# A change to a kernel

A Trainium2 kernel in raw Bass. Each change is traced through the code before it is run; then its result is given, and at the end why.

## The inputs

From the reference program:

~~~python
kernel_name = 'mk_flamingo_gated_d1_seqx_r4_ca9f71'
~~~

The reference program's inputs, by name, type and shape:

~~~text
x: float32 [4, 512, 256]
ctx_512: float32 [4, 1601, 128]
g_xattn: float32 [1]
g_ffn: float32 [1]
L0_xattn_Wk: float32 [256, 256]
L0_xattn_bk: float32 [256]
L0_xattn_Wq: float32 [256, 256]
L0_xattn_bq: float32 [256]
L0_xattn_Wv: float32 [256, 256]
L0_xattn_bv: float32 [256]
L0_xattn_Wck: float32 [128, 256]
L0_xattn_bck: float32 [256]
L0_xattn_Wcq: float32 [256, 256]
L0_xattn_bcq: float32 [256]
L0_xattn_Wcv: float32 [128, 256]
L0_xattn_bcv: float32 [256]
L0_xattn_Wp: float32 [256, 256]
L0_xattn_bp: float32 [256]
L0_ffn_sg: float32 [704, 256]
L0_ffn_su: float32 [704, 256]
L0_ffn_sd: float32 [256, 704]
L0_ffn_rg: float32 [7, 704, 256]
L0_ffn_ru: float32 [7, 704, 256]
L0_ffn_rd: float32 [7, 256, 704]
L0_ffn_wr: float32 [7, 256]
L0_ffn_rb: float32 [7]
~~~

## The kernel

This version passes the check below. Parts that the changes do not touch are left out, as marked.

~~~python
from contextlib import ExitStack
import concourse.bass as bass
from concourse import mybir
F32 = mybir.dt.float32
BF16 = mybir.dt.bfloat16
ACT = mybir.ActivationFunctionType
ALU = mybir.AluOpType
AX_X = mybir.AxisListType.X
P = 128
B, T, C = 4, 512, 256
TC, CC = 1601, 128
H, D = 16, 16
NU = B * H
TT = T // P
NT = B * TT
CT = -(-TC // P)
CTAIL = TC - (CT - 1) * P
VT = TT + CT
NE, I = 8, 704
IT = -(-I // P)
ITAIL = I - (IT - 1) * P
SCALE = float(D) ** -0.5
EPS = 1e-5
LOW = -1e30
KROWS = 6 * D
MROWS = 2
VW = 32
NSEL = D + 1
CCH = [(0, 401), (401, 801), (801, 1201), (1201, 1601)]
X, Y = True, False
GROUPS = [[(X, 0, 0), (X, 1, 512)], [(X, 2, 0), (Y, 0, 512)], [(Y, 1, 0), (Y, 3, 384), (Y, 2, 512)],
          [(X, 3, 0), (X, 4, 512)], [(X, 5, 0), (X, 6, 512)], [(X, 7, 0), (X, 8, 512)],
          [(X, 9, 0), (X, 10, 512)], [(X, 11, 0), (X, 12, 512)]]
BUFFER = [0, 1, 4, 2, 0, 1, 2, 3]
NBUF = 5
NG = len(GROUPS)
BATCHES = [[(X, 0), (X, 1), (X, 2), (Y, 0)], [(X, 3), (X, 4), (X, 5), (Y, 1)],
           [(X, 6), (X, 7), (X, 8), (Y, 2)], [(X, 9), (X, 10), (X, 11), (Y, 3), (X, 12)]]
AFTER = [1, 4, 5, 7]
NPV = len(BATCHES)
FREED = [-1, -1, 0, 0, 1, 1, 2, 0]
WHERE = {(c, kt): (BUFFER[g], c0) for g, grp in enumerate(GROUPS) for c, kt, c0 in grp}
NMAX = TT * (len(CCH) + 1)
NR = 3
CPAD = CT * P
HALF = NMAX // 2
def schedule():
    base = []
    for g in range(NG):
        base += [(("score", g, i), T if c else T - kt * P) for i, (c, kt, _) in enumerate(GROUPS[g])]
        if g == 1:
            base.append((("values", -1), 2900))
        if g == 2:
            base += [(("values", 0), 2200), (("norm",), 1000)]
        if g == 5:
            base += [(("values", 1), 2200), (("rows",), 400)]
        if g == 6:
            base.append((("values", 2), 2200))
    total = sum(w for _, w in base)
    out, done, c = [], 0, 0
    for item, w in base:
        out.append(item)
        done += w
        while c < NMAX and done * NMAX >= (c + 0.7) * total:
            out.append(("max", c))
            c += 1
    return out + [("max", k) for k in range(c, NMAX)]
OUTPUTS_AT = 6
def run_steps(eng, step):
    step(0, 0, False, True, True)
    with eng.Fori(0, NU // NR - 1) as i:
        for r in range(NR):
            step(i * NR + (r + 1), (r + 1) % NR, True, True, True)
    for u in range(NR * (NU // NR - 1) + 1, NU):
        step(u, u % NR, True, u + 1 < NU, u + 2 < NU)
def width(cross, kt):
    return T if cross else T - kt * P
PE_ORDER = schedule()
def program(nc, a):
    ctx = ExitStack()
    with ctx:
        def sb(name, shape, dt=F32):
            return ctx.enter_context(nc.sbuf_tensor(name, shape, dt))
        def sem(name):
            return ctx.enter_context(nc.semaphore(name))
        q_parts = nc.dram_tensor("q_parts", (NU, 3 * D, 2 * T), BF16, kind="Internal").ap()
        k_parts = nc.dram_tensor("k_parts", (NU, 3 * D, T + TC), BF16, kind="Internal").ap()
        ps = ctx.enter_context(nc.psum_tensor("ps", [P, 7, 512], F32))
        ps7 = ctx.enter_context(nc.psum_tensor("ps7", [P, 512], F32))
# ... lines 90 to 97 left out
        big = sb("big", [P, B * TC])
        ctxT = big
        ytok = big[:, 0:NT * C].rearrange("p (t c) -> p t c", t=NT)
        identb = sb("identb", [P, P], BF16)
        maskq = sb("maskq", [P, P], BF16)
        maskk = sb("maskk", [P, P], BF16)
        consts = sb("consts", [P, 3 * P])
        ident = consts[:, 0:P]
        sel = sb("sel", [P, 2 * NSEL])
        wq = sb("wq", [P, 3, 2, C])
# ... lines 108 to 122 left out
        NB = 4
        work = sb("work", [P, 3 * 1024])
# ... lines 125 to 127 left out
        qst = sb("qst", [P, NR, 2, T], BF16)
        kst = sb("kst", [P, NR, T + CPAD], BF16)
        vst = sb("vst", [P, NR, VT, VW])
        pr = big[:, 0:NBUF * 1024].rearrange("p (b t) -> p b t", b=NBUF)
        mx = sb("mx", [P, TT, len(CCH) + 1])
        mneg = sb("mneg", [P, 2, TT])
        mparts = sb("mparts", [P, 2, TT, MROWS], BF16)
        osb = sb("osb", [P, T])
        rsum = sb("rsum", [P, TT, 2])
        yc = sb("yc", [P, TT, D])
        ys = sb("ys", [P, TT, D])
        lg, lg2, key, s1, s2, wts = [spare[:, NT * NE * i:NT * NE * (i + 1)].rearrange("p (t e) -> p t e", t=NT)
                                     for i in range(6)]
        m1 = sb("m1", [P, NT])
# ... lines 142 to 146 left out
        WUP = 2 * I
        WDN = IT * C
        def wview(par, off, n):
            o = par * (2 * WUP + WDN) + off
            return arena[:, o:o + n]
# ... lines 152 to 160 left out
        S = {n: sem(n) for n in names}
# ... lines 162 to 176 left out
        LOADED = 16 * len(weight_loads)
        pieces = []
        for b in range(B):
            pieces += [("turn", b, k) for k in range(2)]
            pieces += [("split", b, t, hf, 0, T) for t in range(3) for hf in range(2)]
            pieces += [("split", b, 3, hf, c0, c1) for hf in range(2) for c0, c1 in CCH]
            pieces += [("value", b, t) for t in range(VT)]
        split_of = {}
        for n, p in enumerate(pieces):
            if p[0] == "split":
                split_of[n] = len(split_of)
        NSPLIT = len(split_of)
        turn_end = {b: 1 + max(n for n, p in enumerate(pieces) if p[:2] == ("turn", b)) for b in range(B)}
        def scratch(b, t, hf, part, c0, c1):
            dst, at = ((q_parts, 0), (q_parts, T), (k_parts, 0), (k_parts, T))[t]
            row = part if t < 2 else 2 - part
            u0 = b * H + hf * (H // 2)
            return dst[u0:u0 + H // 2, row * D:(row + 1) * D, at + c0:at + c1]
        @block.sync
        def _(sp):
            sp.dma_start(x[:, :, :], a["x"].rearrange("(t p) c -> p t c", p=P)).then_inc(S["x_loaded"], 16)
            for dst, src in weight_loads:
                sp.dma_start(dst, src).then_inc(S["loaded"], 16)
            for n, p in enumerate(pieces):
                if p[0] != "split":
                    continue
                _, b, t, hf, c0, c1 = p
                s = split_of[n]
                sp.wait_ge(S["split_done"], s + 1)
                for part, buf in enumerate((hi, mid, lo)):
                    sp.dma_start(scratch(b, t, hf, part, c0, c1), buf[:, s % NB, 0:c1 - c0]).then_inc(scr[s % NB], 16)
            for i in range(NB):
                sp.wait_ge(scr[i], 48 * len(range(i, NSPLIT, NB)))
            def stack_loads(u, r):
                for d0, d1 in ((0, 48), (48, 80), (80, 96)):
                    n = d1 - d0
                    sp.dma_start(qst[d0:d1, r, :, :].rearrange("p i t -> p (i t)"),
                                 q_parts[bass.ds(u, 1), 0:n, :].rearrange("a r t -> (a r) t")).then_inc(stack[r], 16)
                    sp.dma_start(kst[d0:d1, r, 0:T + TC],
                                 k_parts[bass.ds(u, 1), 48 - n:48, :].rearrange("a r t -> (a r) t")).then_inc(stack[r], 16)
            sp.wait_ge(S["pool_chain"], 6)
            for r in range(NR):
                stack_loads(r, r)
            with sp.Fori(0, NU // NR - 1) as i:
                for r in range(NR):
                    sp.wait_ge(S["qk_done"], i * (NR * NG) + NG * (r + 1))
                    stack_loads(i * NR + (NR + r), r)
            sp.wait_ge(S["qk_done"], (NU - NR) * NG)
            stack_loads(NU - 1, (NU - 1) % NR)
            def expert_loads(e, par):
                sp.dma_start(wg_e[par], a["eg"][bass.ds(e, 1)].rearrange("a (k p) i -> p (a k) i", p=P)).then_inc(wload[par], 16)
                sp.dma_start(wu_e[par], a["eu"][bass.ds(e, 1)].rearrange("a (k p) i -> p (a k) i", p=P)).then_inc(wload[par], 16)
                sp.dma_start(wd_e[par][:, 0:IT - 1, :],
                             a["ed"][bass.ds(e, 1), 0:(IT - 1) * P].rearrange("a (i p) c -> p (a i) c", p=P)).then_inc(wload[par], 16)
                sp.dma_start(wd_e[par][0:ITAIL, IT - 1, :],
                             a["ed"][bass.ds(e, 1), (IT - 1) * P:I].rearrange("a p c -> (a p) c")).then_inc(wload[par], 16)
            sp.wait_ge(S["pv_done"], NU * NPV)
            expert_loads(0, 0)
            expert_loads(1, 1)
            with sp.Fori(0, NE // 2 - 1) as i:
                for par in range(2):
                    sp.wait_ge(S["down_mm"], i * 8 + 4 * (par + 1))
                    expert_loads(i * 2 + (par + 2), par)
            for t in range(NT):
                sp.wait_ge(S["x2_ready"], NT + t + 1)
                sp.dma_start(a["out"].rearrange("(t p) c -> p t c", p=P)[:, t, :], x[:, t, :]).then_inc(S["stored"], 16)
            sp.wait_ge(S["stored"], 16 * NT)
        @block.tensor
        def _(pe):
            def layer_turn(bank, b, k):
                for t in range(TT):
                    mm = pe.transpose(bank[:, t * P:(t + 1) * P], xn[:, b * TT + t, k * P:(k + 1) * P], ident)
                return mm
            pe.wait_ge(S["loaded"], LOADED)
            for n, p in enumerate(pieces):
# ... lines 252 to 269 left out
                else:
# ... lines 271 to 275 left out
                    else:
                        k0 = (t - TT) * P
                        kn = min(P, TC - k0)
                        mm = pe.matmul(bk[0:kn, 0:C], ctxT[:, b * TC + k0:b * TC + k0 + kn], wcv[:, :],
                                       start=True, stop=True)
                mm.then_inc(S["prep_mm"], 1)
            def max_piece(v, r, c):
                qt, j = divmod(c, len(CCH) + 1)
                out = ps[:, 4 + c % 2, :]
                if not (isinstance(v, int) and v == 0 and c < 2):
                    pe.wait_ge(S["max_red"], v * NMAX + (c - 1))
                if j < len(CCH):
                    c0, c1 = CCH[j]
                    mm = pe.matmul(out[:, 0:c1 - c0], qst[0:KROWS, r, 1, qt * P:(qt + 1) * P],
                                   kst[0:KROWS, r, T + c0:T + c1], start=True, stop=True)
                else:
                    n = (qt + 1) * P
                    pe.matmul(out[:, 0:n], qst[0:KROWS, r, 0, qt * P:(qt + 1) * P], kst[0:KROWS, r, 0:n],
                              start=True, stop=False)
                    mm = pe.matmul(out[:, n - P:n], identb[:, :], maskq[:, :], start=False, stop=True)
                mm.then_inc(S["max_mm"], 1)
            def score(u, r, g, i):
                cross, kt, c0 = GROUPS[g][i]
                bk = ps[:, 2 * (g % 2) + c0 // 512, :]
                o0 = c0 % 512
                w = width(cross, kt)
                if cross:
                    mm = pe.matmul(bk[:, 0:w], kst[0:KROWS + MROWS, r, T + kt * P:T + (kt + 1) * P],
                                   qst[0:KROWS + MROWS, r, 1, :], start=True, stop=True)
                else:
                    pe.matmul(bk[:, o0:o0 + w], kst[0:KROWS + MROWS, r, kt * P:(kt + 1) * P],
                              qst[0:KROWS + MROWS, r, 0, kt * P:T], start=True, stop=False)
                    mm = pe.matmul(bk[:, o0:o0 + P], identb[:, :], maskk[:, :], start=False, stop=True)
                if i == len(GROUPS[g]) - 1:
                    mm.then_inc(S["qk_done"], 1)
            def values(u, r, i):
                pe.wait_ge(S["exp_done"], u * NG + (AFTER[i] + 1))
                for cross, kt in BATCHES[i]:
                    buf, c0 = WHERE[cross, kt]
                    o0 = 0 if cross else kt * P
                    kn = CTAIL if cross and kt == CT - 1 else P
                    tiles = [(kt % 3 if cross else 3, o0, T)]
                    if cross and kt == CT - 1:
                        tiles = [(q, q * 172, min(T, (q + 1) * 172)) for q in range(3)]
                    for q, a0, a1 in tiles:
                        mm = pe.matmul(ps[32 * q:32 * q + VW, 6, a0:a1], vst[0:kn, r, TT + kt if cross else kt, :],
                                       pr[0:kn, buf, c0 + a0 - o0:c0 + a1 - o0],
                                       start=(kt < 3 if cross else kt == 0),
                                       stop=(kt == CT - 1 if cross else kt == TT - 1), skip_group_check=True)
                mm.then_inc(S["pv_done"], 1)
            def max_rows(v):
                pe.wait_ge(S["m_split"], v + 1)
                for i in range(2):
                    for t in range(TT):
                        r = 64 + 32 * i
                        mm = pe.matmul(ps7[r:r + MROWS, t * P:(t + 1) * P], mparts[:, i, t, :], identb[:, :],
                                       start=True, stop=True)
                mm.then_inc(S["rows_tr"], 1)
            def step(u, r, prev, nxt, nxt2):
                for item in PE_ORDER:
                    if item[0] == "score":
                        g = item[1]
                        if item[2] == 0:
                            if g == 0:
                                pe.wait_ge(S["rows_ready"], u * 2 + 2)
                            if prev or g >= 2:
                                pe.wait_ge(S["exp_done"], u * NG + (g - 1))
                        score(u, r, g, item[2])
                    elif item[0] == "values":
                        if item[1] < 0:
                            if prev:
                                values(u - 1, (r - 1) % NR, NPV - 1)
                            continue
                        if item[1] == 0:
                            pe.wait_ge(S["v_ready"], u + 1)
                            if prev:
                                pe.wait_ge(S["o_evac"], u)
                        values(u, r, item[1])
                    elif item[0] == "norm" and prev:
                        norm(u)
                    elif item[0] == "rows" and nxt:
                        if prev:
                            pe.wait_ge(S["y_parts"], u * 2)
                        max_rows(u + 1)
                    elif item[0] == "max":
                        c = item[1]
                        if c < HALF and nxt:
                            max_piece(u + 1, (r + 1) % NR, c + HALF)
                        elif c >= HALF and nxt2:
                            if c == HALF:
                                r2 = (r + 2) % NR
                                pe.wait_ge(stack[r2], (u + 2 - r2) * 32 + 96)
                            max_piece(u + 2, (r + 2) % NR, c - HALF)
            def norm(u):
                for t in range(TT):
                    mm = pe.matmul(ps7[:, t * 2 * NSEL:(t + 1) * 2 * NSEL], osb[:, t * P:(t + 1) * P], sel[:, :],
                                   start=True, stop=True)
                mm.then_inc(S["norm_mm"], 1)
            pe.wait_ge(S["prep_freed"], len(pieces))
            pe.wait_ge(S["pool_chain"], 6)
            pe.wait_ge(S["setup_done"], 1)
# ... lines 377 to 381 left out
                max_piece(1, 1, c)
            max_rows(0)
            run_steps(pe, step)
            values(NU - 1, (NU - 1) % NR, NPV - 1)
            pe.wait_ge(S["o_evac"], NU)
            pe.wait_ge(S["y_parts"], 2 * (NU - 1))
            norm(NU)
            pe.wait_ge(S["y_tokens"], B)
            for n in range(8):
# ... lines 391 to 394 left out
                for t in range(TT):
                    mm = pe.transpose(bk[:, t * P:(t + 1) * P], ytok[:, b * TT + t, k * P:(k + 1) * P], ident)
                mm.then_inc(S["tail_mm"], 1)
            for t in range(NT):
                bk = ps[:, 4 + t % 2, 0:C]
                pe.wait_ge(S["tail_freed"], 8 if t < 2 else 8 + t - 1)
                for k in range(2):
                    mm = pe.matmul(bk, xnT[:, k, t * P:(t + 1) * P], wp[:, k, :], start=(k == 0), stop=(k == 1))
                mm.then_inc(S["tail_mm"], 1)
            pe.wait_ge(S["ln_done"], 2 * NT)
            for n in range(8):
                b, k = divmod(n, 2)
                if n >= 4:
                    pe.wait_ge(S["tail_freed"], 8 + NT + n - 3)
                layer_turn(ps[:, n % 4, :], b, k).then_inc(S["tail_mm"], 1)
            pe.wait_ge(S["tail_freed"], 16 + NT)
            for t in range(NT):
                for k in range(2):
                    mm = pe.matmul(ps7[:, t * NE:t * NE + NE - 1], xnT[:, k, t * P:(t + 1) * P], wr[:, k, :],
                                   start=(k == 0), stop=(k == 1))
            mm.then_inc(S["logits_mm"], 1)
            def expert(e, par, first):
                pe.wait_ge(wload[par], (e - par) * 32 + 64)
# ... lines 418 to 444 left out
        def _(act):
            act.wait_ge(S["std_ready"], 1)
            act.activation(sd[:, :], sd[:, :], ACT.Sqrt).then_inc(S["sqrt_done"], 1)
            for n, p in enumerate(pieces):
                if p[0] != "split":
                    continue
                _, b, t, hf, c0, c1 = p
                s = split_of[n]
                act.wait_ge(S["prep_mm"], n + 1)
                if s >= NB:
                    act.wait_ge(scr[s % NB], 48 * (s // NB))
                act.activation(hi[:, s % NB, 0:c1 - c0], ps[:, n % 7, 0:c1 - c0], ACT.Identity,
                               bias=bqk[:, t, hf:hf + 1]).then_inc(S["hi_done"], 1)
            def rows(v, r):
                act.wait_ge(S["rows_tr"], v + 1)
                for i in range(2):
                    p0 = 64 + 32 * i
                    act.activation(qst[KROWS:KROWS + MROWS, r, i, :], ps7[p0:p0 + MROWS, :], ACT.Copy
                                   ).then_inc(S["rows_ready"], 1)
            def sums_out(u):
                act.wait_ge(S["pv_done"], u * NPV)
                act.activation(osb[:, :], ps[:, 6, :], ACT.Copy).then_inc(S["o_evac"], 1)
            def step(u, r, prev, nxt, nxt2):
                for g in range(NG):
                    act.wait_ge(S["qk_done"], u * NG + (g + 1))
                    if prev or FREED[g] > 0:
                        act.wait_ge(S["pv_done"], u * NPV + FREED[g])
                    n = sum(width(c, kt) for c, kt, _ in GROUPS[g])
                    act.activation(pr[:, BUFFER[g], 0:n],
                                   ps[:, 2 * (g % 2):2 * (g % 2) + 2, :].rearrange("p b n -> p (b n)")[:, 0:n],
                                   ACT.Exp, scale=SCALE).then_inc(S["exp_done"], 1)
                    if g == 1 and prev:
                        sums_out(u)
                    if g == 5 and nxt:
                        rows(u + 1, (r + 1) % NR)
            rows(0, 0)
            run_steps(act, step)
            sums_out(NU)
            act.activation(tg[:, :], gates[:, :], ACT.Tanh).then_inc(S["tanh_done"], 1)
            act.wait_ge(S["std_ready"], 2)
            act.activation(sd[:, :], sd[:, :], ACT.Sqrt).then_inc(S["sqrt_done"], 1)
            act.wait_ge(S["gap_ready"], 1)
            act.activation(e2[:, :], e2[:, :], ACT.Exp).then_inc(S["exp2_done"], 1)
            def expert(e, first):
                for k0 in range(B * IT):
                    m = ITAIL if k0 % IT == IT - 1 else P
                    act.wait_ge(S["up_mm"], e * (B * IT) + (k0 + 1))
                    if not (first and k0 < 2):
                        act.wait_ge(S["h_done"], e * (B * IT) + (k0 - 1))
                    act.activation(sg[0:m, k0 % 2, :], ps[0:m, 2 * (k0 % 2), :], ACT.Silu).then_inc(S["silu_done"], 1)
            expert(0, True)
            with act.Fori(1, NE) as e:
                expert(e, False)
        @block.gpsimd
        def _(pool):
            pool.memset(v_all[:, :, VT - 1, :], 0.0).then_inc(S["pool_chain"], 1)
            pool.wait_ge(S["pool_chain"], 1)
            pool.memset(vst[:, :, :, D + 1:VW], 0.0).then_inc(S["pool_chain"], 1)
            pool.wait_ge(S["pool_chain"], 2)
            pool.memset(vst[:, :, :, D:D + 1], 1.0).then_inc(S["pool_chain"], 1)
            pool.wait_ge(S["pool_chain"], 3)
            pool.memset(kst[0:KROWS, :, T + TC:T + CPAD], 0.0).then_inc(S["pool_chain"], 1)
            pool.wait_ge(S["pool_chain"], 4)
            pool.memset(kst[KROWS:KROWS + MROWS, :, 0:T + TC], 1.0).then_inc(S["pool_chain"], 1)
            pool.wait_ge(S["pool_chain"], 5)
            pool.memset(kst[KROWS:KROWS + MROWS, :, T + TC:T + CPAD], 0.0).then_inc(S["pool_chain"], 1)
            pool.wait_ge(S["pool_chain"], 6)
            for n, p in enumerate(pieces):
                if p[0] != "split":
                    continue
                _, b, t, hf, c0, c1 = p
                s = split_of[n]
                w = c1 - c0
                pool.wait_ge(S["prep_freed"], n + 1)
                if s >= NB:
                    pool.wait_ge(scr[s % NB], 48 * (s // NB))
                if s:
                    pool.wait_ge(S["split_done"], s)
                pool.tensor_copy(mid[:, s % NB, 0:w], res[:, s % NB, 0:w]).then_inc(S["mid_done"], 1)
                pool.wait_ge(S["mid_done"], s + 1)
                pool.tensor_tensor(lo[:, s % NB, 0:w], res[:, s % NB, 0:w], mid[:, s % NB, 0:w],
                                   ALU.subtract).then_inc(S["split_done"], 1)
            def value_copy(v, r):
                src = v_all[:, bass.ds(v, 1), :, :]
                pool.tensor_copy(vst[:, r:r + 1, :, 0:D], src).then_inc(S["v_ready"], 1)
            def step(u, r, prev, nxt, nxt2):
                if nxt:
                    if prev:
                        pool.wait_ge(S["pv_done"], u * NPV)
                    pool.wait_ge(S["v_ready"], u + 1)
                    value_copy(u + 1, (r + 1) % NR)
            pool.wait_ge(S["prep_freed"], len(pieces))
            value_copy(0, 0)
            run_steps(pool, step)
        @block.vector
        def _(dve):
            chain = [0]
            def link(ins):
                chain[0] += 1
                ins.then_inc(S["dve_chain"], 1)
                dve.wait_ge(S["dve_chain"], chain[0])
            def layernorm(k):
                for t in range(NT):
                    link(dve.bn_stats(st[:, t, :], x[:, t, :]))
                    link(dve.bn_aggr(mv[:, t, :], st[:, t, :]))
                dve.tensor_scalar(sd[:, :], mv[:, :, 1], EPS, None, ALU.add).then_inc(S["std_ready"], 1)
                dve.wait_ge(S["sqrt_done"], k)
                link(dve.reciprocal(rs[:, :], sd[:, :]))
                for t in range(NT):
                    dve.tensor_scalar(xn[:, t, :], x[:, t, :], mv[:, t, 0:1], rs[:, t:t + 1],
                                      ALU.subtract, ALU.mult).then_inc(S["ln_done"], 1)
            dve.wait_ge(S["x_loaded"], 16)
            layernorm(1)
            dve.wait_ge(S["loaded"], LOADED)
            dve.tensor_copy(maskq[:, :], consts[:, P:2 * P])
            dve.tensor_copy(maskk[:, :], consts[:, 2 * P:3 * P])
            dve.tensor_copy(identb[:, :], consts[:, 0:P]).then_inc(S["setup_done"], 1)
            dve.wait_ge(S["pool_chain"], 1)
            for n, p in enumerate(pieces):
# ... lines 564 to 568 left out
                elif p[0] == "split":
# ... lines 570 to 574 left out
                    dve.scalar_tensor_tensor(out=res[:, s % NB, 0:c1 - c0], in0=bk[:, 0:c1 - c0],
                                             scalar=bqk[:, t, hf:hf + 1], in1=hi[:, s % NB, 0:c1 - c0],
                                             op0=ALU.add, op1=ALU.subtract).then_inc(S["prep_freed"], 1)
                else:
                    t = p[2]
                    kn = CTAIL if t == VT - 1 else P
                    dve.tensor_tensor(v_all[0:kn, b * H:(b + 1) * H, t, :],
                                      bk[0:kn, 0:C].rearrange("p (h d) -> p h d", h=H),
                                      bv[0:kn, 0 if t < TT else 1, :].rearrange("p (h d) -> p h d", h=H),
                                      ALU.add).then_inc(S["prep_freed"], 1)
            def reduce_piece(v, c):
                qt, j = divmod(c, len(CCH) + 1)
                dve.wait_ge(S["max_mm"], v * NMAX + (c + 1))
                if j < len(CCH):
                    out, w = mx[:, qt, j:j + 1], CCH[j][1] - CCH[j][0]
                else:
                    out, w = mneg[:, 0, qt:qt + 1], (qt + 1) * P
                dve.tensor_reduce(out, ps[:, 4 + c % 2, 0:w], AX_X, ALU.max).then_inc(S["max_red"], 1)
            def max_parts(v):
                dve.wait_ge(S["max_red"], v * NMAX + NMAX)
                dve.tensor_reduce(mneg[:, 1, :], mx[:, :, 0:len(CCH)], AX_X, ALU.max).then_inc(S["m_all"], 1)
                dve.wait_ge(S["m_all"], v + 1)
                dve.tensor_scalar(mparts[:, :, :, 0], mneg[:, :, :], -1.0, None, ALU.mult).then_inc(S["m_hi"], 1)
                dve.wait_ge(S["m_hi"], v + 1)
                dve.scalar_tensor_tensor(out=mparts[:, :, :, 1], in0=mneg[:, :, :], scalar=-1.0, in1=mparts[:, :, :, 0],
                                         op0=ALU.mult, op1=ALU.subtract).then_inc(S["m_split"], 1)
            def outputs(u):
                nm = ps7[:, 0:TT * 2 * NSEL].rearrange("p (t s d) -> p t s d", t=TT, s=2)
                dve.wait_ge(S["norm_mm"], u)
                dve.reciprocal(rsum[:, :, :], nm[:, :, :, D]).then_inc(S["rsum_ready"], 1)
                dve.wait_ge(S["rsum_ready"], u)
                for i, part in enumerate((yc, ys)):
                    dve.tensor_tensor(part[:, :, :], nm[:, :, i, 0:D],
                                      rsum[:, :, i:i + 1].to_broadcast([P, TT, D]), ALU.mult).then_inc(S["y_parts"], 1)
                dve.wait_ge(S["y_parts"], u * 2)
                dve.tensor_tensor(y[:, bass.ds(u - 1, 1), :, :], yc[:, :, :], ys[:, :, :], ALU.add).then_inc(S["y_done"], 1)
            def step(u, r, prev, nxt, nxt2):
                for c in range(NMAX):
                    if c < HALF and nxt:
                        reduce_piece(u + 1, c + HALF)
                    elif c >= HALF and nxt2:
                        reduce_piece(u + 2, c - HALF)
                    if c == OUTPUTS_AT and prev:
                        outputs(u)
                    if c == HALF - 1 and nxt:
                        max_parts(u + 1)
            dve.wait_ge(S["prep_freed"], len(pieces))
            for c in range(NMAX):
                reduce_piece(0, c)
            max_parts(0)
            for c in range(HALF):
                reduce_piece(1, c)
            run_steps(dve, step)
            outputs(NU)
            dve.wait_ge(S["tanh_done"], 1)
            dve.wait_ge(S["y_done"], NU)
            for b in range(B):
                dve.tensor_copy(ytok[:, b * TT:(b + 1) * TT, :].rearrange("p t (h d) -> p t h d", h=H),
                                y[:, b * H:(b + 1) * H, :, :].rearrange("p h t d -> p t h d")).then_inc(S["y_tokens"], 1)
            for n in range(8):
                b, k = divmod(n, 2)
                dve.wait_ge(S["tail_mm"], n + 1)
                dve.tensor_copy(xnT[:, k, b * T:(b + 1) * T], ps[:, n % 4, :]).then_inc(S["tail_freed"], 1)
            for t in range(NT):
                dve.wait_ge(S["tail_mm"], 9 + t)
                row = osb[:, (t % 2) * C:(t % 2 + 1) * C]
                if t >= 2:
                    dve.wait_ge(S["x2_ready"], t - 1)
                dve.tensor_tensor(row, ps[:, 4 + t % 2, 0:C], bv[:, 2, :], ALU.add).then_inc(S["tail_freed"], 1)
                dve.wait_ge(S["tail_freed"], 9 + t)
                dve.scalar_tensor_tensor(out=x[:, t, :], in0=row, scalar=tg[:, 0:1], in1=x[:, t, :],
                                         op0=ALU.mult, op1=ALU.add).then_inc(S["x2_ready"], 1)
            dve.wait_ge(S["x2_ready"], NT)
            layernorm(2)
            for n in range(8):
                b, k = divmod(n, 2)
                dve.wait_ge(S["tail_mm"], 9 + NT + n)
                dve.tensor_copy(xnT[:, k, b * T:(b + 1) * T], ps[:, n % 4, :]).then_inc(S["tail_freed"], 1)
            link(dve.memset(lg[:, :, NE - 1:NE], -3e38))
            dve.wait_ge(S["logits_mm"], 1)
            link(dve.tensor_tensor(lg[:, :, 0:NE - 1], ps7[:, 0:NT * NE].rearrange("p (t e) -> p t e", t=NT)[:, :, 0:NE - 1],
                                   rb[:, 0:NE - 1].unsqueeze(1).to_broadcast([P, NT, NE - 1]), ALU.add))
            def first_largest(src, m, s):
                full = [P, NT, NE]
                link(dve.tensor_reduce(m[:, :], src[:, :, :], AX_X, ALU.max))
                link(dve.tensor_tensor(s[:, :, :], src[:, :, :], m[:, :].unsqueeze(2).to_broadcast(full), ALU.is_equal))
                link(dve.tensor_tensor(key[:, :, :], s[:, :, :], desc[:, :].unsqueeze(1).to_broadcast(full), ALU.mult))
                link(dve.tensor_reduce(km[:, :], key[:, :, :], AX_X, ALU.max))
                link(dve.tensor_tensor(s[:, :, :], key[:, :, :], km[:, :].unsqueeze(2).to_broadcast(full), ALU.is_equal))
# ... lines 664 to 678 left out
            def expert(e, first):
                for tb in range(B):
                    for it in range(IT):
# ... lines 682 to 686 left out
                        dve.tensor_tensor(hT[tb % 2][0:m, it, :], sg[0:m, k0 % 2, :], ps[0:m, 2 * (k0 % 2) + 1, :],
                                          ALU.mult).then_inc(S["h_done"], 1)
                    dve.wait_ge(S["down_mm"], e * B + (tb + 1))
                    for t in range(TT):
# ... lines 691 to 699 left out
            for t in range(NT):
                dve.scalar_tensor_tensor(out=x[:, t, :], in0=acc[:, t, :], scalar=tg[:, 1:2], in1=x[:, t, :],
                                         op0=ALU.mult, op1=ALU.add).then_inc(S["x2_ready"], 1)
def kernel(**inputs):
    import numpy as np
# ... lines 705 to 707 left out
    def over(v, n):
        return np.broadcast_to(v.reshape(1, n), (P, n))
    future = np.triu(np.full((P, P), LOW, np.float32), 1)
    consts = np.concatenate([np.eye(P, dtype=np.float32), future, future.T], axis=1)
    sel = np.zeros((P, 2 * NSEL), np.float32)
    for q in range(4):
        for d in range(NSEL):
# ... lines 715 to 732 left out
    aps = {k: nc.dram_tensor("in_" + k, v.shape, F32, kind="ExternalInput").ap() for k, v in arrays.items()}
    aps["out"] = nc.dram_tensor("out", (B * T, C), F32, kind="ExternalOutput").ap()
# ... lines 735 to 738 left out
~~~

## The check

Each version is built for the chip and then run in the instruction-level simulator with its race detector on. The run must end, and the outputs must be finite and agree with the reference within bounds. A version can fail by a data race, a semaphore race, a deadlock, NaN or inf, wrong values, a read of memory that it has not written, or a refusal by the build. The simulator fills memory that was never written with NaN and refuses most reads of bytes that still belong to an earlier tile.

## Change 1, to the kernel above

~~~diff
--- before.py
+++ after.py
@@ -26,46 +26,40 @@
 MROWS = 2
 VW = 32
 NSEL = D + 1
-CCH = [(0, 401), (401, 801), (801, 1201), (1201, 1601)]
+CHUNK = 512
+NCH = TC // CHUNK
+TAIL = TC - NCH * CHUNK
+MAX_PIECES = [("cross", qt, j) for qt in range(TT) for j in range(NCH)] + [("tail",), ("pair",), ("self", 2), ("self", 3)]
+NMAX = len(MAX_PIECES)
 X, Y = True, False
 GROUPS = [[(X, 0, 0), (X, 1, 512)], [(X, 2, 0), (Y, 0, 512)], [(Y, 1, 0), (Y, 3, 384), (Y, 2, 512)],
           [(X, 3, 0), (X, 4, 512)], [(X, 5, 0), (X, 6, 512)], [(X, 7, 0), (X, 8, 512)],
           [(X, 9, 0), (X, 10, 512)], [(X, 11, 0), (X, 12, 512)]]
-BUFFER = [0, 1, 4, 2, 0, 1, 2, 3]
-NBUF = 5
+BUFFER = [0, 1, 2, 3, 4, 1, 5, 3]
+BUF_AT = [0, 1024, 2048, 2816, 3840, 4864]
+BUF_END = 5888
 NG = len(GROUPS)
 BATCHES = [[(X, 0), (X, 1), (X, 2), (Y, 0)], [(X, 3), (X, 4), (X, 5), (Y, 1)],
-           [(X, 6), (X, 7), (X, 8), (Y, 2)], [(X, 9), (X, 10), (X, 11), (Y, 3), (X, 12)]]
+           [(X, 6), (X, 7), (X, 8), (Y, 2), (Y, 3)], [(X, 9), (X, 10), (X, 11), (X, 12)]]
 AFTER = [1, 4, 5, 7]
-NPV = len(BATCHES)
-FREED = [-1, -1, 0, 0, 1, 1, 2, 0]
-WHERE = {(c, kt): (BUFFER[g], c0) for g, grp in enumerate(GROUPS) for c, kt, c0 in grp}
-NMAX = TT * (len(CCH) + 1)
+NPV = 2 * len(BATCHES)
+FREED = [-6, -2, -2, 0, -2, 2, 0, 4]
+WHERE = {(c, kt): BUF_AT[BUFFER[g]] + c0 for g, grp in enumerate(GROUPS) for c, kt, c0 in grp}
 NR = 3
 CPAD = CT * P
 HALF = NMAX // 2
 def schedule():
-    base = []
+    out = []
     for g in range(NG):
-        base += [(("score", g, i), T if c else T - kt * P) for i, (c, kt, _) in enumerate(GROUPS[g])]
-        if g == 1:
-            base.append((("values", -1), 2900))
-        if g == 2:
-            base += [(("values", 0), 2200), (("norm",), 1000)]
-        if g == 5:
-            base += [(("values", 1), 2200), (("rows",), 400)]
+        tiles = [("score", g, i) for i in range(len(GROUPS[g]))]
+        out += tiles[:1] + [("max", 2 * g)] + tiles[1:] + [("values", g - 3)]
+        if g == 4:
+            out.append(("norm",))
         if g == 6:
-            base.append((("values", 2), 2200))
-    total = sum(w for _, w in base)
-    out, done, c = [], 0, 0
-    for item, w in base:
-        out.append(item)
-        done += w
-        while c < NMAX and done * NMAX >= (c + 0.7) * total:
-            out.append(("max", c))
-            c += 1
-    return out + [("max", k) for k in range(c, NMAX)]
-OUTPUTS_AT = 6
+            out.append(("rows",))
+        out.append(("max", 2 * g + 1))
+    return out
+OUTPUTS_AT = 9
 def run_steps(eng, step):
     step(0, 0, False, True, True)
     with eng.Fori(0, NU // NR - 1) as i:
@@ -73,6 +67,7 @@
             step(i * NR + (r + 1), (r + 1) % NR, True, True, True)
     for u in range(NR * (NU // NR - 1) + 1, NU):
         step(u, u % NR, True, u + 1 < NU, u + 2 < NU)
+PREP_CHUNKS = [(0, 401), (401, 801), (801, 1201), (1201, 1601)]
 def width(cross, kt):
     return T if cross else T - kt * P
 PE_ORDER = schedule()
@@ -99,9 +94,9 @@
         ctxT = big
         ytok = big[:, 0:NT * C].rearrange("p (t c) -> p t c", t=NT)
         identb = sb("identb", [P, P], BF16)
-        maskq = sb("maskq", [P, P], BF16)
+        maskq = sb("maskq", [P, 3 * P], BF16)
         maskk = sb("maskk", [P, P], BF16)
-        consts = sb("consts", [P, 3 * P])
+        consts = sb("consts", [P, 5 * P])
         ident = consts[:, 0:P]
         sel = sb("sel", [P, 2 * NSEL])
         wq = sb("wq", [P, 3, 2, C])
@@ -128,14 +123,13 @@
         qst = sb("qst", [P, NR, 2, T], BF16)
         kst = sb("kst", [P, NR, T + CPAD], BF16)
         vst = sb("vst", [P, NR, VT, VW])
-        pr = big[:, 0:NBUF * 1024].rearrange("p (b t) -> p b t", b=NBUF)
-        mx = sb("mx", [P, TT, len(CCH) + 1])
+        pr = big[:, 0:BUF_END]
+        mx = sb("mx", [P, TT, NCH + 1])
         mneg = sb("mneg", [P, 2, TT])
         mparts = sb("mparts", [P, 2, TT, MROWS], BF16)
-        osb = sb("osb", [P, T])
+        osb = work[:, 2 * T:3 * T]
         rsum = sb("rsum", [P, TT, 2])
-        yc = sb("yc", [P, TT, D])
-        ys = sb("ys", [P, TT, D])
+        yb = sb("yb", [P, 1, TT, 2, D])
         lg, lg2, key, s1, s2, wts = [spare[:, NT * NE * i:NT * NE * (i + 1)].rearrange("p (t e) -> p t e", t=NT)
                                      for i in range(6)]
         m1 = sb("m1", [P, NT])
@@ -179,7 +173,7 @@
         for b in range(B):
             pieces += [("turn", b, k) for k in range(2)]
             pieces += [("split", b, t, hf, 0, T) for t in range(3) for hf in range(2)]
-            pieces += [("split", b, 3, hf, c0, c1) for hf in range(2) for c0, c1 in CCH]
+            pieces += [("split", b, 3, hf, c0, c1) for hf in range(2) for c0, c1 in PREP_CHUNKS]
             pieces += [("value", b, t) for t in range(VT)]
         split_of = {}
         for n, p in enumerate(pieces):
@@ -280,19 +274,30 @@
                                        start=True, stop=True)
                 mm.then_inc(S["prep_mm"], 1)
             def max_piece(v, r, c):
-                qt, j = divmod(c, len(CCH) + 1)
                 out = ps[:, 4 + c % 2, :]
                 if not (isinstance(v, int) and v == 0 and c < 2):
                     pe.wait_ge(S["max_red"], v * NMAX + (c - 1))
-                if j < len(CCH):
-                    c0, c1 = CCH[j]
-                    mm = pe.matmul(out[:, 0:c1 - c0], qst[0:KROWS, r, 1, qt * P:(qt + 1) * P],
-                                   kst[0:KROWS, r, T + c0:T + c1], start=True, stop=True)
+                kind = MAX_PIECES[c][0]
+                qx = qst[0:KROWS, r, 1, :]
+                qs = qst[0:KROWS, r, 0, :]
+                if kind == "cross":
+                    _, qt, j = MAX_PIECES[c]
+                    mm = pe.matmul(out, qx[:, qt * P:(qt + 1) * P],
+                                   kst[0:KROWS, r, T + j * CHUNK:T + (j + 1) * CHUNK], start=True, stop=True)
+                elif kind == "tail":
+                    for qt in range(TT):
+                        mm = pe.matmul(out[:, qt * TAIL:(qt + 1) * TAIL], qx[:, qt * P:(qt + 1) * P],
+                                       kst[0:KROWS, r, T + NCH * CHUNK:T + TC], start=True, stop=True)
+                elif kind == "pair":
+                    for qt in range(2):
+                        o = out[:, qt * 2 * P:(qt + 1) * 2 * P]
+                        pe.matmul(o, qs[:, qt * P:(qt + 1) * P], kst[0:KROWS, r, 0:2 * P], start=True, stop=False)
+                        mm = pe.matmul(o, identb[:, :], maskq[:, P - qt * P:3 * P - qt * P], start=False, stop=True)
                 else:
+                    qt = MAX_PIECES[c][1]
                     n = (qt + 1) * P
-                    pe.matmul(out[:, 0:n], qst[0:KROWS, r, 0, qt * P:(qt + 1) * P], kst[0:KROWS, r, 0:n],
-                              start=True, stop=False)
-                    mm = pe.matmul(out[:, n - P:n], identb[:, :], maskq[:, :], start=False, stop=True)
+                    pe.matmul(out[:, 0:n], qs[:, qt * P:(qt + 1) * P], kst[0:KROWS, r, 0:n], start=True, stop=False)
+                    mm = pe.matmul(out[:, n - P:n], identb[:, :], maskq[:, P:2 * P], start=False, stop=True)
                 mm.then_inc(S["max_mm"], 1)
             def score(u, r, g, i):
                 cross, kt, c0 = GROUPS[g][i]
@@ -309,19 +314,23 @@
                 if i == len(GROUPS[g]) - 1:
                     mm.then_inc(S["qk_done"], 1)
             def values(u, r, i):
-                pe.wait_ge(S["exp_done"], u * NG + (AFTER[i] + 1))
-                for cross, kt in BATCHES[i]:
-                    buf, c0 = WHERE[cross, kt]
-                    o0 = 0 if cross else kt * P
+                batch, half = divmod(i, 2)
+                pe.wait_ge(S["exp_done"], u * NG + (AFTER[batch] + 1))
+                for cross, kt in BATCHES[batch]:
+                    first = 0 if cross else kt * P
+                    a0, a1 = max(first, half * T // 2), (half + 1) * T // 2
                     kn = CTAIL if cross and kt == CT - 1 else P
-                    tiles = [(kt % 3 if cross else 3, o0, T)]
+                    tiles = [(kt % 3 if cross else 3, a0, a1)]
                     if cross and kt == CT - 1:
-                        tiles = [(q, q * 172, min(T, (q + 1) * 172)) for q in range(3)]
-                    for q, a0, a1 in tiles:
-                        mm = pe.matmul(ps[32 * q:32 * q + VW, 6, a0:a1], vst[0:kn, r, TT + kt if cross else kt, :],
-                                       pr[0:kn, buf, c0 + a0 - o0:c0 + a1 - o0],
-                                       start=(kt < 3 if cross else kt == 0),
-                                       stop=(kt == CT - 1 if cross else kt == TT - 1), skip_group_check=True)
+                        tiles = [(q, a0 + 86 * q, min(a1, a0 + 86 * (q + 1))) for q in range(3)]
+                    for q, b0, b1 in tiles:
+                        if b0 >= b1:
+                            continue
+                        c0 = WHERE[cross, kt] + b0 - first
+                        mm = pe.matmul(ps[32 * q:32 * q + VW, 6, b0:b1], vst[0:kn, r, TT + kt if cross else kt, :],
+                                       pr[0:kn, c0:c0 + b1 - b0],
+                                       start=(batch == 0 and half == 0), stop=(batch == len(BATCHES) - 1),
+                                       skip_group_check=True)
                 mm.then_inc(S["pv_done"], 1)
             def max_rows(v):
                 pe.wait_ge(S["m_split"], v + 1)
@@ -342,20 +351,19 @@
                                 pe.wait_ge(S["exp_done"], u * NG + (g - 1))
                         score(u, r, g, item[2])
                     elif item[0] == "values":
-                        if item[1] < 0:
-                            if prev:
-                                values(u - 1, (r - 1) % NR, NPV - 1)
-                            continue
-                        if item[1] == 0:
-                            pe.wait_ge(S["v_ready"], u + 1)
-                            if prev:
-                                pe.wait_ge(S["o_evac"], u)
-                        values(u, r, item[1])
+                        if item[1] < 0 and prev:
+                            values(u - 1, (r - 1) % NR, NPV + item[1])
+                        elif item[1] >= 0:
+                            if item[1] == 0:
+                                pe.wait_ge(S["v_ready"], u + 1)
+                                if prev:
+                                    pe.wait_ge(S["o_evac"], u)
+                            values(u, r, item[1])
                     elif item[0] == "norm" and prev:
                         norm(u)
                     elif item[0] == "rows" and nxt:
                         if prev:
-                            pe.wait_ge(S["y_parts"], u * 2)
+                            pe.wait_ge(S["y_parts"], u)
                         max_rows(u + 1)
                     elif item[0] == "max":
                         c = item[1]
@@ -382,9 +390,10 @@
                 max_piece(1, 1, c)
             max_rows(0)
             run_steps(pe, step)
-            values(NU - 1, (NU - 1) % NR, NPV - 1)
+            for i in range(3):
+                values(NU - 1, (NU - 1) % NR, NPV - 3 + i)
             pe.wait_ge(S["o_evac"], NU)
-            pe.wait_ge(S["y_parts"], 2 * (NU - 1))
+            pe.wait_ge(S["y_parts"], NU - 1)
             norm(NU)
             pe.wait_ge(S["y_tokens"], B)
             for n in range(8):
@@ -470,12 +479,13 @@
                     if prev or FREED[g] > 0:
                         act.wait_ge(S["pv_done"], u * NPV + FREED[g])
                     n = sum(width(c, kt) for c, kt, _ in GROUPS[g])
-                    act.activation(pr[:, BUFFER[g], 0:n],
+                    c0 = BUF_AT[BUFFER[g]]
+                    act.activation(pr[:, c0:c0 + n],
                                    ps[:, 2 * (g % 2):2 * (g % 2) + 2, :].rearrange("p b n -> p (b n)")[:, 0:n],
                                    ACT.Exp, scale=SCALE).then_inc(S["exp_done"], 1)
-                    if g == 1 and prev:
+                    if g == 2 and prev:
                         sums_out(u)
-                    if g == 5 and nxt:
+                    if g == 6 and nxt:
                         rows(u + 1, (r + 1) % NR)
             rows(0, 0)
             run_steps(act, step)
@@ -527,15 +537,24 @@
             def value_copy(v, r):
                 src = v_all[:, bass.ds(v, 1), :, :]
                 pool.tensor_copy(vst[:, r:r + 1, :, 0:D], src).then_inc(S["v_ready"], 1)
+            def head_output(u):
+                dst = y[:, bass.ds(u - 1, 1), :, :]
+                pool.wait_ge(S["y_parts"], u)
+                pool.tensor_tensor(dst, yb[:, 0:1, :, 0, :], yb[:, 0:1, :, 1, :], ALU.add).then_inc(S["y_done"], 1)
             def step(u, r, prev, nxt, nxt2):
                 if nxt:
                     if prev:
                         pool.wait_ge(S["pv_done"], u * NPV)
-                    pool.wait_ge(S["v_ready"], u + 1)
                     value_copy(u + 1, (r + 1) % NR)
+                    pool.wait_ge(S["v_ready"], u + 2)
+                if prev:
+                    head_output(u)
+                    pool.wait_ge(S["y_done"], u)
             pool.wait_ge(S["prep_freed"], len(pieces))
             value_copy(0, 0)
+            pool.wait_ge(S["v_ready"], 1)
             run_steps(pool, step)
+            head_output(NU)
         @block.vector
         def _(dve):
             chain = [0]
@@ -556,8 +575,8 @@
             dve.wait_ge(S["x_loaded"], 16)
             layernorm(1)
             dve.wait_ge(S["loaded"], LOADED)
-            dve.tensor_copy(maskq[:, :], consts[:, P:2 * P])
-            dve.tensor_copy(maskk[:, :], consts[:, 2 * P:3 * P])
+            dve.tensor_copy(maskq[:, :], consts[:, P:4 * P])
+            dve.tensor_copy(maskk[:, :], consts[:, 4 * P:5 * P])
             dve.tensor_copy(identb[:, :], consts[:, 0:P]).then_inc(S["setup_done"], 1)
             dve.wait_ge(S["pool_chain"], 1)
             for n, p in enumerate(pieces):
@@ -583,49 +602,66 @@
                                       bv[0:kn, 0 if t < TT else 1, :].rearrange("p (h d) -> p h d", h=H),
                                       ALU.add).then_inc(S["prep_freed"], 1)
             def reduce_piece(v, c):
-                qt, j = divmod(c, len(CCH) + 1)
+                out = ps[:, 4 + c % 2, :]
+                piece = MAX_PIECES[c]
                 dve.wait_ge(S["max_mm"], v * NMAX + (c + 1))
-                if j < len(CCH):
-                    out, w = mx[:, qt, j:j + 1], CCH[j][1] - CCH[j][0]
+                if c == 0 and not (isinstance(v, int) and v == 0):
+                    dve.wait_ge(S["m_all"], v)
+                if piece[0] == "pair" and not (isinstance(v, int) and v == 0):
+                    dve.wait_ge(S["m_split"], v)
+                if piece[0] == "cross":
+                    m = mx[:, piece[1], piece[2]:piece[2] + 1]
+                elif piece[0] == "tail":
+                    m, out = mx[:, :, NCH], out[:, 0:TT * TAIL].rearrange("p (q k) -> p q k", q=TT)
+                elif piece[0] == "pair":
+                    m, out = mneg[:, 0, 0:2], out.rearrange("p (q k) -> p q k", q=2)
                 else:
-                    out, w = mneg[:, 0, qt:qt + 1], (qt + 1) * P
-                dve.tensor_reduce(out, ps[:, 4 + c % 2, 0:w], AX_X, ALU.max).then_inc(S["max_red"], 1)
-            def max_parts(v):
-                dve.wait_ge(S["max_red"], v * NMAX + NMAX)
-                dve.tensor_reduce(mneg[:, 1, :], mx[:, :, 0:len(CCH)], AX_X, ALU.max).then_inc(S["m_all"], 1)
-                dve.wait_ge(S["m_all"], v + 1)
-                dve.tensor_scalar(mparts[:, :, :, 0], mneg[:, :, :], -1.0, None, ALU.mult).then_inc(S["m_hi"], 1)
-                dve.wait_ge(S["m_hi"], v + 1)
-                dve.scalar_tensor_tensor(out=mparts[:, :, :, 1], in0=mneg[:, :, :], scalar=-1.0, in1=mparts[:, :, :, 0],
-                                         op0=ALU.mult, op1=ALU.subtract).then_inc(S["m_split"], 1)
-            def outputs(u):
+                    m, out = mneg[:, 0, piece[1]:piece[1] + 1], out[:, 0:(piece[1] + 1) * P]
+                dve.tensor_reduce(m, out, AX_X, ALU.max).then_inc(S["max_red"], 1)
+            def max_parts(v, i):
+                if i == 0:
+                    dve.wait_ge(S["max_red"], v * NMAX + NMAX)
+                    dve.tensor_reduce(mneg[:, 1, :], mx[:, :, :], AX_X, ALU.max).then_inc(S["m_all"], 1)
+                if i == 1:
+                    dve.wait_ge(S["m_all"], v + 1)
+                    dve.tensor_scalar(mparts[:, :, :, 0], mneg[:, :, :], -1.0, None, ALU.mult).then_inc(S["m_hi"], 1)
+                if i == 2:
+                    dve.wait_ge(S["m_hi"], v + 1)
+                    dve.scalar_tensor_tensor(out=mparts[:, :, :, 1], in0=mneg[:, :, :], scalar=-1.0,
+                                             in1=mparts[:, :, :, 0], op0=ALU.mult, op1=ALU.subtract
+                                             ).then_inc(S["m_split"], 1)
+            def outputs(u, i):
                 nm = ps7[:, 0:TT * 2 * NSEL].rearrange("p (t s d) -> p t s d", t=TT, s=2)
-                dve.wait_ge(S["norm_mm"], u)
-                dve.reciprocal(rsum[:, :, :], nm[:, :, :, D]).then_inc(S["rsum_ready"], 1)
-                dve.wait_ge(S["rsum_ready"], u)
-                for i, part in enumerate((yc, ys)):
-                    dve.tensor_tensor(part[:, :, :], nm[:, :, i, 0:D],
-                                      rsum[:, :, i:i + 1].to_broadcast([P, TT, D]), ALU.mult).then_inc(S["y_parts"], 1)
-                dve.wait_ge(S["y_parts"], u * 2)
-                dve.tensor_tensor(y[:, bass.ds(u - 1, 1), :, :], yc[:, :, :], ys[:, :, :], ALU.add).then_inc(S["y_done"], 1)
+                if i == 0:
+                    dve.wait_ge(S["norm_mm"], u)
+                    dve.reciprocal(rsum[:, :, :], nm[:, :, :, D]).then_inc(S["rsum_ready"], 1)
+                if i == 1:
+                    dve.wait_ge(S["rsum_ready"], u)
+                    if not (isinstance(u, int) and u == 1):
+                        dve.wait_ge(S["y_done"], u - 1)
+                    dve.tensor_tensor(yb[:, 0, :, :, :], nm[:, :, :, 0:D],
+                                      rsum[:, :, :].unsqueeze(3).to_broadcast([P, TT, 2, D]), ALU.mult
+                                      ).then_inc(S["y_parts"], 1)
             def step(u, r, prev, nxt, nxt2):
                 for c in range(NMAX):
                     if c < HALF and nxt:
                         reduce_piece(u + 1, c + HALF)
                     elif c >= HALF and nxt2:
                         reduce_piece(u + 2, c - HALF)
-                    if c == OUTPUTS_AT and prev:
-                        outputs(u)
-                    if c == HALF - 1 and nxt:
-                        max_parts(u + 1)
+                    if nxt and HALF - 1 <= c < HALF + 2:
+                        max_parts(u + 1, c - HALF + 1)
+                    if prev and OUTPUTS_AT <= c < OUTPUTS_AT + 2:
+                        outputs(u, c - OUTPUTS_AT)
             dve.wait_ge(S["prep_freed"], len(pieces))
             for c in range(NMAX):
                 reduce_piece(0, c)
-            max_parts(0)
+            for i in range(3):
+                max_parts(0, i)
             for c in range(HALF):
                 reduce_piece(1, c)
             run_steps(dve, step)
-            outputs(NU)
+            for i in range(2):
+                outputs(NU, i)
             dve.wait_ge(S["tanh_done"], 1)
             dve.wait_ge(S["y_done"], NU)
             for b in range(B):
@@ -708,7 +744,8 @@
     def over(v, n):
         return np.broadcast_to(v.reshape(1, n), (P, n))
     future = np.triu(np.full((P, P), LOW, np.float32), 1)
-    consts = np.concatenate([np.eye(P, dtype=np.float32), future, future.T], axis=1)
+    consts = np.concatenate([np.eye(P, dtype=np.float32), np.zeros((P, P), np.float32), future,
+                             np.full((P, P), LOW, np.float32), future.T], axis=1)
     sel = np.zeros((P, 2 * NSEL), np.float32)
     for q in range(4):
         for d in range(NSEL):
~~~

### Trace

1. The diff, hunk by hunk.
   - Constants: `CCH` gives way to `MAX_PIECES` (NCH=3, TAIL=65, 12+4 entries, NMAX=16, HALF=8). There are new `BUFFER`, `BUF_AT`, `BATCHES` and `FREED`, and NPV=8.
   - `schedule()` is rewritten; `OUTPUTS_AT=9`; `PREP_CHUNKS` is added.
   - `maskq` becomes 3P wide and `consts` 5P.
   - `pr` is flat; `mx` is [P,4,4]; `osb` becomes a view of `work`; `yb` replaces `yc`/`ys`.
   - PE: `max_piece` (banks 4/5), `values` in halves (bank 6), `step`, epilogue.
   - ACT: exp addresses; `sums_out` at g==2, `rows` at g==6.
   - Pool: `head_output` added, `v_ready` wait moved.
   - DVE: masks, `reduce_piece`, split `max_parts` and `outputs`.
   - Host: the `consts` array.

2. Space. `maskq` adds 512 B and `consts` 1024 B. `osb` gives back 2048 B, `yc`/`ys` 512 B and `mx` 16 B, and `yb` takes 512 B. The total shrinks. `BUF_END`=5888 lies inside `big`, which has 4*1601=6404 columns.

3. Are the `pr` buffers reused too early? Values indices 0..7 are batch*2+half.
   - g0 (slot 0: X0, X1, batch 0) needs the previous unit's count 2, so 8u-6.
   - g1 takes slot 1 from the previous g5 (X7, X8, batch 2): 8u-2.
   - g2 (Y1, Y3, Y2, last in batch 2): 8u-2. Its 768 columns are 2048..2816.
   - g3 takes slot 3 from the previous g7 (batch 3): 8u.
   - g4 (X5, X6): 8u-2. g5 takes slot 1 from this unit's g1 (batch 0): 8u+2.
   - g6 (X9, X10): 8u. g7 takes slot 3 from this unit's g3 (batch 1): 8u+4.

   `FREED = [-6, -2, -2, 0, -2, 2, 0, 4]` matches all eight. In unit 0 only the positive entries wait.

4. Do values run after their exps? `AFTER` = 1,4,5,7. Batch 1 needs X5 in g4; batch 2 needs X8 in g5 and Y2, Y3 in g2; batch 3 needs X12 in g7. All agree.

5. Can PE and ACT block each other? PE issues values 5,6,7 of u-1 after g0,g1,g2, and 0..4 of u after g3..g7.
   - ACT g1 needs 8u-2, met by index 5 after g0. ACT g3 needs 8u, met by index 7 after g2.
   - ACT g5 needs 8u+2, met by index 1 after g4. PE's g5 score needs only exp 8u+4.
   - ACT g7 needs 8u+4, met by index 3 after g6.
   - `sums_out(u)` follows exp g2 and needs 8u; PE waits `o_evac` only before index 0, after g3's scores, which need exp 8u+2.

   There is no cycle. The epilogue issues indices 5,6,7 of the last unit, so pv_done ends at 64*8, the count SP waits for.

6. Do the halves accumulate correctly in bank 6? `start=(batch == 0 and half == 0)`. Batch 0 visits quadrants 0,1,2,3 once each. The Trainium skill's PSUM page states that a starting matmul clears the written bits of the whole 2 KiB bank on its quadrants. Thus half 1 of batch 0 finds clear bits at columns 256:512 and overwrites; later batches add.
   - Y1: columns 128:256, then 256:512. Y2: empty, then 256:512. Y3: a0=384, a1=256 is skipped, then 384:512.
   - X12: 0:86, 86:172, 172:256, and the same plus 256.
   - Addresses use `WHERE + b0 - first`; Y3 gives 2048+384+0. `mm` is always bound before the increment.

   Quadrant 3 never receives stop. The earlier code also left columns of quadrants without one (X12 stopped only 172 columns of each), and the PSUM page gives stop no effect. Closed.

7. Max pieces. In "pair", the second start clears bits after the first pair's mask has already been added, so nothing is lost. `maskq` is [0, future, LOW]: qt=0 takes columns P:3P (future, LOW), qt=1 takes 0:2P (0, future), and the self pieces take P:2P. `maskk` is the fifth block, future.T. "tail" fills 4*65=260 columns. All outputs fit one bank. Parity c%2 continues across units since 16 is even, and the wait `v*16 + c-1` covers the piece two before.

8. Reductions. Tail [P,4,65] to `mx[:, :, 3]`, pair [P,2,256] to `mneg[:,0,0:2]`, and all 16 `mx` cells are written before `max_parts` i=0.
   - Is `mx` overwritten while being read? Piece 0 of u+2 waits m_all >= u+2, set at c=7 just before.
   - Is `mneg` overwritten early? The pair of u+1 waits m_split >= u+1, set in the previous step at c=9. `mneg[:,1]` is written later still.
   - `mparts` is rewritten after max_mm waits that follow the previous `max_rows` on PE, whose matmuls complete in order.

9. DVE against PE in a middle step. DVE's c=9 does a reduce, `max_parts` 2 and `outputs` 0, which waits norm_mm; PE puts norm before max 9. `outputs` 1 is at c=10, fed by max 10 in g5. PE's rows in g6 wait m_split u+2 and y_parts u, both then reachable. y_parts is now one per unit, and the waits read `u` and `NU - 1` accordingly.

10. ps7. Norm(u) writes after the g0 wait on rows_ready; `max_rows(u+1)` after y_parts u, by which time both DVE reads are done; ACT's rows read follows. Bank accesses are ordered. Does reciprocal(u) overwrite `rsum` under the previous multiply? Norm(u) sits behind PE's wait y_parts u-1, so norm_mm carries that order.

11. `yb` and `y`. The DVE multiply waits y_done u-1 before rewriting `yb`; Pool waits y_parts u, adds and increments y_done. All operands are SBUF on Pool; shapes are [P,1,4,16] throughout. On DVE the shape is [P,4,2,16] with one PSUM tensor. Pool's `head_output(NU)` meets the final y_done 64. Pool step u waits pv_done 8u, then y_parts u; neither depends on a later Pool action.

12. `osb` in `work` columns 1024:1536. The views at lines 125-127 are left out. If they hold the split buffers, SP waits every `scr` count before stack loads, the loads gate PE's scores and those gate ACT's first `sums_out`. The rewrite of `osb` by `sums_out(u)` follows rows(u)'s rows_tr wait, after norm(u-1); the last one follows pv_done 512, after norm(63). Closed as far as printed.

13. vst slots: `value_copy(u+1)` waits pv_done 8u, well after unit u-2 finished with that slot. The v_ready wait merely moved behind the copy.

14. Nothing failing was found. The riskiest new access is half 1's non-starting matmul onto columns 256:512 of bank 6, closed by the half-0 start clearing each quadrant's whole bank; next is `osb` over `work`, ordered through `scr` and the stack loads. The forecast is that the version passes.

Verdict before the run: it passes the check (chance of passing: 86 in 100).

### Result

The version passed the check.

## Why change 1 passed

A near version deadlocked:

~~~text
DeadlockException: Deadlock detected!
simulate(): machine quiescent with 6 timeline(s) still parked — deadlock:
  Core 0: PE waits for DVE, DVE waits for PE.
  The program has branches, so an instruction said to be still to come may never run.
  Core 0: PE is stuck at I-1216 (EventSemaphore, just before kernel.py:340): y_parts (Sem132) is 0 and must be >= 1. DVE I-4915 (TensorTensor, kernel.py:642) would add 1, but comes 6 instructions after I-4904, where DVE is stuck; 6 more instructions would add to it.
[cut]
~~~

From that version to this one:

~~~diff
--- before.py
+++ after.py
@@ -56,9 +56,9 @@
         if g == 4:
             out.append(("norm",))
-        if g == 5:
+        if g == 6:
             out.append(("rows",))
         out.append(("max", 2 * g + 1))
     return out
-OUTPUTS_AT = 11
+OUTPUTS_AT = 9
 def run_steps(eng, step):
     step(0, 0, False, True, True)
~~~

The place most easily broken is the two-way dependence between PE and DVE over `S["y_parts"]`. PE's `rows` item waits `pe.wait_ge(S["y_parts"], u)`. DVE supplies that count in `outputs(u, 1)`, issued at `c == OUTPUTS_AT + 1`, behind `reduce_piece` for that `c`, which waits on PE's `max` item of the same number. So `rows` must stand after that `max` in PE's order.

Here `OUTPUTS_AT = 9` puts the multiply at c=10. PE issues max 10 inside g5, while `if g == 6:` puts `rows` just before max 13. `outputs(u, 0)` at c=9 waits for norm, which g4 places before max 9.

The near version had `rows` in g5, just before max 11, and `OUTPUTS_AT = 11`, so the multiply came at c=12, behind the reductions of 11 and 12. PE therefore held back max 11 until y_parts, and DVE held back y_parts until max 11. The message fits u=1: PE stuck with y_parts at 0 needing 1, and DVE's I-4915 behind I-4904. The awaited semaphore at I-4904 is cut; likely it is `max_mm` for c=11. By the printed order either changed line alone would break this cycle (not run). The deciding rule, that each engine passes its waits in program order, comes from the code and the message.

On a chip. No chip run of this version is shown, and a pass in the simulator leaves that open.

The trace in hindsight. Step 9 decided it: it placed norm before max 9, the multiply at c=10 behind max 10 in g5, and the `rows` wait in g6. It did not spell out that max 11 and max 12 also precede `rows`, which is the margin the near version lacked.

Step 6 is false in an aside: "X12 stopped only 172 columns of each". The earlier tiles were 0:172, 172:344 and 344:512, so the third had 168. Nothing in the verdict depends on it.

Step 12 rested on left-out lines for what else lives in `work`. The pass settles in the simulator that `osb` there meets no race, and that the half-wise accumulation in bank 6 gives right values.

To carry over. When a schedule moves a wait on one engine or the producing instruction on another, number both engines' items and check that everything queued ahead of the producer can be fed by items issued before the wait.
